# A change to a kernel

A Trainium2 kernel in raw Bass. Each change is traced through the code before it is run; then its result is given, and at the end why.

## The inputs

From the reference program:

~~~python
kernel_name = 'mk_cond_resid_d4_seqx_r4_e9dcd7'
~~~

The reference program's inputs, by name, type and shape:

~~~text
x: float32 [128, 64, 256]
itok_B_0_7: int32 [128]
condB_deltat: float32 [128]
itok_B_0_63: int32 [128]
L0_cond_weight: float32 [8, 256, 256]
L0_cond_bias: float32 [8, 256]
L1_cond_amplitudes: float32 [64]
L1_cond_frequencies: float32 [64]
L2_cond_W: float32 [64, 256, 256]
L2_cond_b: float32 [64, 256]
L3_cond_wi: float32 [1024, 256]
L3_cond_wo: float32 [256, 1024]
L3_cond_common_wi_a: float32 [16, 256]
L3_cond_common_wi_b: float32 [1024, 16]
L3_cond_common_wo_a: float32 [16, 1024]
L3_cond_common_wo_b: float32 [256, 16]
L3_cond_experts_wi_a: float32 [8, 16, 256]
L3_cond_experts_wi_b: float32 [8, 1024, 16]
L3_cond_experts_wo_a: float32 [8, 16, 1024]
L3_cond_experts_wo_b: float32 [8, 256, 16]
~~~

## The kernel

This version passes the check below. Parts that the changes do not touch are left out, as marked.

~~~python
from contextlib import ExitStack
import numpy as np
import concourse.bass as bass
from concourse import mybir
FP32 = mybir.dt.float32
F32R = mybir.dt.float32r
BF16 = mybir.dt.bfloat16
I32 = mybir.dt.int32
ALU = mybir.AluOpType
ACT = mybir.ActivationFunctionType
P = 128
BATCH, SEQ, D = 128, 64, 256
F = 1024
EXPERTS, RANK = 8, 16
CATEGORIES = 64
SPG = 4
GT = SPG * SEQ
GROUPS = BATCH // SPG
TILES = GT // P
HALVES = D // P
FT = F // P
PAIRS = FT // 2
PARTS = 3
PRODUCTS = [(2, 0), (0, 2), (1, 1), (1, 0), (0, 1), (0, 0)]
STACK_ROW = {(2, 0): 0, (1, 0): 16, (0, 0): 32, (1, 1): 64, (0, 1): 80, (0, 2): 96}
# ... lines 26 to 55 stand in the diff
        def sb(name, shape, dtype=FP32, stack=ctx):
            return stack.enter_context(nc.sbuf_tensor(name, shape, dtype))
# ... lines 58 to 71 stand in the diff
        x_sb = sb("x_sb", [P, TILES, D])
        rotation = sb("rotation", [P, 2, GT])
        w2_raw = sb("w2_raw", [P, SPG, HALVES * D])
        factors_stage = sb("factors_stage", [P, SPG, FT + HALVES, 2 * RANK], F32R)
        y2_pair = sb("y2_pair", [P, HALVES, 2, GT], F32R)
        scratch = ExitStack()
        wi_nat = sb("wi_nat", [P, FT, D], FP32, scratch)
        wo_nat = sb("wo_nat", [P, HALVES, F], FP32, scratch)
        w0_nat = sb("w0_nat", [P, EXPERTS, HALVES, D], FP32, scratch)
        ia_nat = sb("ia_nat", [P, D], FP32, scratch)
        ib_nat = sb("ib_nat", [P, FT, P], FP32, scratch)
        oa_nat = sb("oa_nat", [P, F], FP32, scratch)
        ob_nat = sb("ob_nat", [P, HALVES, P], FP32, scratch)
        cia = sb("cia", [RANK, D], FP32, scratch)
        cib_nat = sb("cib_nat", [P, FT, RANK], FP32, scratch)
        coa = sb("coa", [RANK, F], FP32, scratch)
        cob_nat = sb("cob_nat", [P, HALVES, RANK], FP32, scratch)
        cia2 = sb("cia2", [RANK, D], FP32, scratch)
        coa2 = sb("coa2", [RANK, F], FP32, scratch)
        cib_t = sb("cib_t", [RANK, F], FP32, scratch)
        cob_t = sb("cob_t", [RANK, D], FP32, scratch)
        rest = sb("rest", [P, REST_PLACES, 512], FP32, scratch)
        b0_nat = sb("b0_nat", [EXPERTS, D], FP32, scratch)
        b2_nat = sb("b2_nat", [CATEGORIES, D], FP32, scratch)
        index_all = sb("index_all", [CATEGORIES, 2, BATCH], I32, scratch)
        index_f = sb("index_f", [CATEGORIES, 2, BATCH], FP32, scratch)
# ... lines 98 to 108 stand in the diff
        x_parts = sb("x_parts", [P, PARTS, HALVES, GT], BF16)
        x_rest = sb("x_rest", [P, HALVES, GT])
        x_bias = sb("x_bias", [P, HALVES, GT])
        y0 = sb("y0", [P, HALVES, GT])
        y0_cos = sb("y0_cos", [P, HALVES, GT])
        y0_sin = sb("y0_sin", [P, HALVES, GT])
        y1 = sb("y1", [P, HALVES, GT])
        y1_rest = sb("y1_rest", [P, HALVES, GT])
        y1_parts = sb("y1_parts", [P, PARTS, HALVES, GT], BF16)
# ... lines 118 to 123 stand in the diff
        ib_stage = sb("ib_stage", [P, SPG, F], BF16)
        ob_stage = sb("ob_stage", [P, SPG, D], BF16)
        hid_pair = sb("hid_pair", [P, FT, 2, GT], F32R)
        out_sb = sb("out_sb", [P, TILES, D])
        banks = [ctx.enter_context(nc.psum_tensor(f"bank{n}", [P, 512], FP32)) for n in range(8)]
        def halves(bank):
            return bank[:, :].rearrange("p (h t) -> p h t", h=HALVES)
        turn_bank = banks[0]
        front_bank = banks[1]
        hidden_banks = banks[2:6]
        out_bank = banks[6]
        low_bank = banks[7]
        stack_bank = low_bank[0:STACK_ROWS, 0:GT]
# ... lines 137 to 139 left out
        in_rot = sem("in_rot")
        in_ia = sem("in_ia")
        in_oa = sem("in_oa")
        in_lora_b = sem("in_lora_b")
        in_common = sem("in_common")
# ... lines 145 to 151 stand in the diff
        rot_sines = sem("rot_sines")
        rot_angles = sem("rot_angles")
# ... lines 154 to 160 stand in the diff
        pre_full = sem("pre_full")
        pre_high = sem("pre_high")
# ... lines 163 to 171 stand in the diff
        out_stored = sem("out_stored")
        x_turned = sem("x_turned")
        l0_full = sem("l0_full")
# ... lines 175 to 177 left out
        spread1_full = sem("spread1_full")
        spread2_full = sem("spread2_full")
# ... lines 180 to 193 left out
        y1_mid = sem("y1_mid")
        y1_split = sem("y1_split")
        y1_biased = sem("y1_biased")
# ... lines 197 to 204 stand in the diff
            sem(f"stack2_{n}") for n in ("high", "rested", "mid", "done"))
        hid_high = [sem(f"hid_high{k}") for k in range(PAIRS)]
        hid_split = [sem(f"hid_split{k}") for k in range(PAIRS)]
# ... lines 208 to 218 left out
        JOBS = []
# ... lines 220 to 225 left out
        def job(name, n=0):
            return [i for i, (_, *which) in enumerate(JOBS) if which == [name, n]][0]
        THREES = [j for j in range(len(JOBS)) if JOBS[j][0] == SPLIT3]
        RESTS = [sum(JOBS[i][0] != COPY for i in range(j + 1)) for j in range(len(JOBS))]
        MID_LAG, LOW_LAG = 1, 2
        def job_views(j):
            how, name, n = JOBS[j]
            bank = banks[j % 8]
            if name == "w0":
                return bank[:, :], [w0_parts[:, n, q, :] for q in range(PARTS)]
            if name == "ia":
                return (bank[:, 0:256].rearrange("p (h e r) -> p h e r", h=HALVES, e=EXPERTS),
                        [factors[:, :, FT:FT + HALVES, RANK * q:RANK * (q + 1)].rearrange("p e h r -> p h e r")
                         for q in range(2)])
            if name == "oa":
                return (bank[:, :].rearrange("p (k e r) -> p k e r", k=4, e=EXPERTS),
# ... lines 242 to 250 stand in the diff
                return bank[0:RANK, 0:D], (cob_t[:, :],)
            if name == "bias":
                return bank[:, :].rearrange("p (h b) -> p h b", h=2 * HALVES), (bias[:],)
            if name == "wi":
                k, c = n % 2, slice(512 * (n // 2), 512 * (n // 2) + 512)
                return bank[:, :], (wi_hi[:, k, c], wi_lo[:, k, c])
            if name == "wo":
                t = slice(2 * n, 2 * n + 2)
                return bank[:, :].rearrange("p (k d) -> p k d", k=2), (wo_hi[:, t, :], wo_lo[:, t, :])
        SP, SCALAR, VECTOR = mybir.EngineType.SP, mybir.EngineType.Activation, mybir.EngineType.DVE
# ... lines 261 to 268 stand in the diff
                max_val=(EXPERTS, CATEGORIES)[which] - 1,
                skip_runtime_bounds_check_because="VectorE clamped the indices to this range")
# ... lines 271 to 273 left out
        def _(sp):
            def load_w0(e):
                sp.dma_start(w0_nat[:, e], w0[e].rearrange("(h p) d -> p h d", p=P)).then_inc(in_w0[e], 16)
            def load_lora_b(nat, factors, t):
                sp.dma_start(nat[:, t, :].rearrange("p (e r) -> p e r", e=EXPERTS),
                             factors[:, P * t:P * (t + 1), :].rearrange("e p r -> p e r")).then_inc(in_lora_b, 16)
            sp.dma_start(ident[:], identity).then_inc(in_ident, 16)
            load_w0(0)
            for half in range(2):
                t = slice(4 * half, 4 * half + 4)
                sp.dma_start(wi_nat[:, t], wi.rearrange("(t p) d -> p t d", p=P)[:, t]).then_inc(in_wi[half], 16)
            sp.dma_start(index_given[:, 0, :], experts.rearrange("(o b) -> o b", o=1)).then_inc(in_index, 16)
            sp.dma_start(index_given[:, 1, :], cats.rearrange("(o b) -> o b", o=1)).then_inc(in_index, 16)
            load_w0(1)
# ... lines 288 to 295 stand in the diff
            load_w0(3)
            sp.dma_start(index_all[:, 0, :], experts.partition_broadcast(CATEGORIES)).then_inc(in_bias, 16)
            sp.dma_start(index_all[:, 1, :], cats.partition_broadcast(CATEGORIES)).then_inc(in_bias, 16)
            sp.dma_start(b0_nat[:], b0).then_inc(in_bias, 16)
            sp.dma_start(b2_nat[:], b2).then_inc(in_bias, 16)
            load_w0(4)
            load_w0(5)
            sp.dma_start(ia_nat[:], experts_wi_a.rearrange("e r d -> (e r) d")).then_inc(in_ia, 16)
            sp.dma_start(oa_nat[:], experts_wo_a.rearrange("e r f -> (e r) f")).then_inc(in_oa, 16)
# ... lines 305 to 310 left out
            sp.dma_start(x_sb[:], x_rows[0]).then_inc(x_in, 16)
            def load_w2(q, s, category):
                sp.dma_start(w2_raw[:, s, :].rearrange("p (h d) -> p h d", h=HALVES),
                             w2[bass.ds(category, 1)].rearrange("o (h p) d -> p (o h) d", p=P)
                             ).then_inc(w2_in[s], 16)
            def load_rotation(q):
                sp.dma_start(rotation[:], rotation_dram[:, bass.ds(GT * q, GT)].partition_broadcast(P)
                             ).then_inc(rotation_in, 16)
            sp.wait_ge(index_ready, 1)
# ... lines 320 to 330 stand in the diff
            def load_categories(q):
                categories = group_indices(SP, 1, q)
                for s in range(SPG):
                    sp.wait_ge(w2_split[s], q)
                    load_w2(q, s, categories[s])
            def load_factors(q):
                sp.wait_ge(y0_sin_done, q)
                load_rotation(q)
            def store(g):
                sp.wait_ge(out_taken, g + 2)
                sp.dma_start(out_rows[bass.ds(g, 1)].rearrange("o p t d -> p (o t) d"), out_sb[:]
# ... lines 342 to 355 left out
            sp.wait_ge(out_stored, 16 * (GROUPS + 1))
        @block.gpsimd
        def _(pool):
# ... lines 359 to 363 left out
            TWO_PI = 2.0 * np.pi
            ROUND = 1.5 * 2.0 ** 23
            C1 = 6.28125
# ... lines 367 to 372 stand in the diff
            pool.wait_ge(in_rot, 48)
            nc.gpsimd.tensor_tensor(rot[:, 2, :], rot[:, 0, :], dt_sb[:, 0:1].to_broadcast([P, SEQ]), ALU.pow)
            then(nc.gpsimd.tensor_tensor(rot[:, 3, :], rot[:, 1, :], dt_sb[:, 0:1].to_broadcast([P, SEQ]), ALU.mult))
            for at, offset, shift in ((4, 0.0, 0.0), (5, 0.25, 0.5 * np.pi)):
                angle = 8 if at == 4 else 9
                then(nc.gpsimd.tensor_scalar(rot[:, at, :], rot[:, 3, :], float(1.0 / TWO_PI), offset, ALU.mult, ALU.add))
# ... lines 379 to 381 left out
                for piece, to in ((C1, at), (C2, at), (C3, at)):
                    then(nc.gpsimd.tensor_scalar(rot[:, 6, :], rot[:, 7, :], -piece, None, ALU.mult))
# ... lines 384 to 386 left out
                last = nc.gpsimd.tensor_scalar(rot[:, angle, :], rot[:, 6, :], -LIMIT, None, ALU.max)
                if at == 4:
                    then(last)
            last.then_inc(rot_angles, 1)
            pool.wait_ge(in_spread, 16)
            nc.gpsimd.tensor_scalar(spread_sb[:], spread_in[:], ALPHA, 1.0, ALU.mult, ALU.mult).then_inc(spread_ready, 1)
# ... lines 393 to 395 left out
            nc.gpsimd.tensor_tensor(rot[:, 13, :], rot[:, 2, :], rot[:, 10, :], ALU.mult).then_inc(rot_trig, 1)
            def w2_take_high(q):
                for s in range(SPG):
                    pool.wait_ge(w2_high[s], q + 1)
                    nc.gpsimd.tensor_tensor(w2_raw[:, s, :], w2_raw[:, s, :], w2_parts[:, s, 0, :],
                                            ALU.subtract).then_inc(w2_rested[s], 1)
            def w2_take_mid(q):
                for s in range(SPG):
                    pool.wait_ge(w2_mid[s], q + 1)
                    nc.gpsimd.tensor_tensor(w2_parts[:, s, 2, :], w2_raw[:, s, :], w2_parts[:, s, 1, :],
                                            ALU.subtract).then_inc(w2_split[s], 1)
# ... lines 407 to 423 left out
        def _(act):
# ... lines 425 to 428 left out
            for j, (how, name, n) in enumerate(JOBS):
                bank, parts = job_views(j)
                act.wait_ge(pre_full, j + 1)
                nc.scalar.copy(parts[0], bank).then_inc(pre_high, 1)
                for i in THREES:
                    if i + MID_LAG == j or (j == len(JOBS) - 1 and i + MID_LAG > j):
                        act.wait_ge(pre_rest, RESTS[i])
                        nc.scalar.copy(job_views(i)[1][1], job_rest(i)).then_inc(pre_mid, 1)
# ... lines 437 to 446 stand in the diff
            def x_take_mid(q):
                act.wait_ge(x_rested, q + 1)
                nc.scalar.copy(x_parts[:, 1], x_rest[:]).then_inc(x_mid, 1)
            def y1_take_high(q):
                act.wait_ge(y1_done, q + 1)
                nc.scalar.copy(y1_parts[:, 0], y1[:]).then_inc(y1_high, 1)
            def y1_take_mid(q):
                act.wait_ge(y1_rested, q + 1)
                nc.scalar.copy(y1_parts[:, 1], y1_rest[:]).then_inc(y1_mid, 1)
            def y2_take_high(q):
# ... lines 457 to 462 stand in the diff
            def stack_take_mid(q, rested, mid):
                act.wait_ge(rested, q + 1)
                nc.scalar.copy(stack[STACK_MID:STACK_ROWS], stack_rest[STACK_MID:STACK_ROWS]).then_inc(mid, 1)
# ... lines 466 to 469 left out
            def w2_take_high(q, samples=range(SPG)):
                for s in samples:
                    act.wait_ge(w2_in[s], 16 * q + 16)
                    nc.scalar.copy(w2_parts[:, s, 0, :], w2_raw[:, s, :]).then_inc(w2_high[s], 1)
            def w2_take_mid(q, samples=range(SPG)):
                for s in samples:
                    act.wait_ge(w2_rested[s], q + 1)
                    nc.scalar.copy(w2_parts[:, s, 1, :], w2_raw[:, s, :]).then_inc(w2_mid[s], 1)
            def take_out(g):
                act.wait_ge(out_turned, g + 1)
                act.wait_ge(out_stored, 16 * g + 16)
                nc.scalar.copy(out_sb[:], turn_bank[:, :].rearrange("p (t d) -> p t d", t=TILES)
                               ).then_inc(out_taken, 1)
# ... lines 483 to 490 stand in the diff
                if front:
                    x_take_high(m)
                hidden_take_high(g, 0)
                hidden_take_high(g, 1)
                if front:
                    x_take_mid(m)
                hidden_take_high(g, 2)
                hidden_take_high(g, 3)
                if middle:
# ... lines 500 to 515 stand in the diff
            act.wait_ge(pre_rest, RESTS[-1])
            act.wait_ge(pre_low, len(THREES))
            act.wait_ge(index_ready, 1)
            act.sem_inc(out_taken, 1)
            act.sem_inc(out_stored, 16)
            w2_take_high(0, [0, 1])
# ... lines 522 to 547 stand in the diff
            y1_take_mid(1)
            with act.Fori(0, GROUPS - 2) as g:
# ... lines 550 to 553 left out
        def _(dve):
            dve.wait_ge(in_index, 32)
            nc.vector.tensor_scalar(index[:, 0, :], index_given[:, 0, :], 0, EXPERTS - 1, ALU.max, ALU.min)
            nc.vector.tensor_scalar(index[:, 1, :], index_given[:, 1, :], 0, CATEGORIES - 1, ALU.max, ALU.min
# ... lines 558 to 574 stand in the diff
                    bank, parts = job_views(j)
                    dve.wait_ge(pre_high, j + 1)
                if how == SPLIT2:
                    nc.vector.tensor_tensor(parts[1], bank, parts[0], ALU.subtract).then_inc(pre_rest, 1)
                if how == SPLIT3:
                    order = THREES.index(j)
                    if order >= REST_PLACES:
                        dve.wait_ge(pre_low, order - REST_PLACES + 1)
                    nc.vector.tensor_tensor(job_rest(j), bank, parts[0], ALU.subtract).then_inc(pre_rest, 1)
                for i in THREES:
                    if i + LOW_LAG == j or (j == len(JOBS) - 1 and i + LOW_LAG > j):
# ... lines 586 to 594 stand in the diff
                                                 w0_parts[:, bass.ds(experts_of[s], 1)].rearrange("p o k c -> p (o k c)"))
# ... lines 596 to 608 stand in the diff
                    last = nc.vector.tensor_copy(factors_stage[:, s].rearrange("p k r -> p (k r)"),
                                                 factors[:, bass.ds(experts_of[s], 1)].rearrange("p o k r -> p (o k r)"))
                last.then_inc(factors_staged, 1)
            def x_take_rest(q):
                dve.wait_ge(x_high, q + 1)
                nc.vector.tensor_tensor(x_rest[:], halves(turn_bank), x_parts[:, 0], ALU.subtract).then_inc(x_rested, 1)
            def x_add_bias(q):
                b = bias[:, 0:HALVES, bass.ds(SPG * q, SPG)].unsqueeze(3)
# ... lines 617 to 619 left out
            def x_take_low(q):
                dve.wait_ge(x_mid, q + 1)
                nc.vector.tensor_tensor(x_parts[:, 2], x_rest[:], x_parts[:, 1], ALU.subtract).then_inc(x_split, 1)
# ... lines 623 to 631 left out
            def rotate(q):
                dve.wait_ge(rotation_in, 16 * q + 16)
                dve.wait_ge(y0_done, q + 1)
                nc.vector.tensor_tensor(y0_cos[:], y0[:], rotation[:, 0, :].unsqueeze(1).to_broadcast([P, HALVES, GT]),
                                        ALU.mult).then_inc(y0_cos_done, 1)
                nc.vector.tensor_tensor(y0_sin[:], y0[:], rotation[:, 1, :].unsqueeze(1).to_broadcast([P, HALVES, GT]),
                                        ALU.mult).then_inc(y0_sin_done, 1)
            def rotate_sum(q):
                dve.wait_ge(y0_cos_done, q + 1)
                dve.wait_ge(y0_sin_done, q + 1)
                nc.vector.tensor_tensor(y1[:, 0], y0_cos[:, 0], y0_sin[:, 1], ALU.subtract)
                nc.vector.tensor_tensor(y1[:, 1], y0_sin[:, 0], y0_cos[:, 1], ALU.add).then_inc(y1_done, 1)
            def y1_take_rest(q):
                dve.wait_ge(y1_high, q + 1)
                nc.vector.tensor_tensor(y1_rest[:], y1[:], y1_parts[:, 0], ALU.subtract).then_inc(y1_rested, 1)
            def y1_take_low(q):
                dve.wait_ge(y1_mid, q + 1)
                nc.vector.tensor_tensor(y1_parts[:, 2], y1_rest[:], y1_parts[:, 1], ALU.subtract).then_inc(y1_split, 1)
            def low_sum(q, full, summed):
                dve.wait_ge(full, q + 1)
# ... lines 652 to 657 stand in the diff
                                        stack[STACK_MID:STACK_ROWS], ALU.subtract).then_inc(rested, 1)
            def stack_take_low(q, mid, done):
                dve.wait_ge(mid, q + 1)
                nc.vector.tensor_tensor(stack[STACK_LOW:STACK_ROWS], stack_rest[STACK_LOW:STACK_ROWS],
                                        stack[STACK_LOW:STACK_ROWS], ALU.subtract).then_inc(done, 1)
            def l2_sum(q):
                dve.wait_ge(l2_full, q + 1)
                dve.wait_ge(y1_biased, q + 1)
                nc.vector.tensor_tensor(y2[:, bass.ds(q % 2, 1)].rearrange("p o h t -> p (o h) t"),
                                        halves(front_bank), y1_bias[:], ALU.add).then_inc(y2_done, 1)
            def y2_take_low(q):
                dve.wait_ge(y2_high, q + 1)
                nc.vector.tensor_tensor(y2_pair[:, :, 1], y2[:, bass.ds(q % 2, 1)].rearrange("p o h t -> p (o h) t"),
                                        y2_pair[:, :, 0], ALU.subtract).then_inc(y2_split, 1)
# ... lines 672 to 676 left out
            def body(g, middle, front):
# ... lines 678 to 682 left out
                if front:
# ... lines 684 to 687 left out
                if front:
                    stage_w0(group_indices(VECTOR, 0, m))
                if middle:
                    experts_of = group_indices(VECTOR, 0, n)
                    l2_sum(n)
                    y2_take_low(n)
# ... lines 694 to 699 stand in the diff
                    l0_sum(m)
                    rotate(m)
                    rotate_sum(m)
# ... lines 703 to 708 stand in the diff
                    stack_take_rest(n, stack1_high, stack1_rested)
                    stage_ob(experts_of)
                    stack_take_low(n, stack1_mid, stack1_done)
                if front:
                    y1_take_low(m)
            dve.wait_ge(pre_full, len(JOBS))
            dve.wait_ge(pre_high, len(JOBS))
            dve.wait_ge(pre_mid, len(THREES))
            dve.wait_ge(pre_rest, RESTS[-1])
            dve.wait_ge(pre_low, len(THREES))
            experts_of = group_indices(VECTOR, 0, 0)
            stage_w0(experts_of)
            x_take_rest(0)
# ... lines 722 to 754 stand in the diff
            stage_ob(experts_of)
            stack_take_low(0, stack1_mid, stack1_done)
# ... lines 757 to 763 left out
        def _(pe):
            pe.wait_ge(in_ident, 16)
            def free(j):
                if j >= 8:
                    pe.wait_ge(pre_high, j - 7)
# ... lines 769 to 773 left out
            for j, (how, name, n) in enumerate(JOBS):
                bank = banks[j % 8]
# ... lines 776 to 778 left out
                if name == "w0":
                    pe.wait_ge(in_w0[n], 16)
                    for k in range(HALVES):
                        for h in range(HALVES):
                            last = nc.tensor.transpose(bank[:, D * k + P * h:D * k + P * (h + 1)],
                                                       w0_nat[:, n, h, P * k:P * (k + 1)], ident[:])
                if name == "ia":
                    for h in range(HALVES):
                        last = nc.tensor.transpose(bank[:, P * h:P * (h + 1)], ia_nat[:, P * h:P * (h + 1)], ident[:])
                if name == "oa":
                    for i in range(4):
                        t = 4 * n + i
                        last = nc.tensor.transpose(bank[:, P * i:P * (i + 1)], oa_nat[:, P * t:P * (t + 1)], ident[:])
                if name == "ib":
                    for i in range(4):
                        last = nc.tensor.transpose(bank[:, P * i:P * (i + 1)], ib_nat[:, 4 * n + i, :], ident[:])
                if name == "ob":
                    for h in range(HALVES):
                        last = nc.tensor.transpose(bank[:, P * h:P * (h + 1)], ob_nat[:, h, :], ident[:])
                if name == "cib":
                    for i in range(4):
                        last = nc.tensor.transpose(bank[0:RANK, P * i:P * (i + 1)], cib_nat[:, 4 * n + i, :], ident[:])
                if name == "cob":
                    for h in range(HALVES):
                        last = nc.tensor.transpose(bank[0:RANK, P * h:P * (h + 1)], cob_nat[:, h, :], ident[:])
                if name == "bias":
                    pe.wait_ge(hot_done, 1)
                    for layer, (table, rows) in enumerate(((b0_nat, EXPERTS), (b2_nat, CATEGORIES))):
                        for h in range(HALVES):
                            c = BATCH * (HALVES * layer + h)
                            last = nc.tensor.matmul(bank[:, c:c + BATCH], table[0:rows, P * h:P * (h + 1)],
                                                    one_hot[0:rows, layer, :], start=True, stop=True)
                if name == "wi":
                    k, half = n % 2, n // 2
                    pe.wait_ge(in_wi[half], 16)
                    if n == 0:
                        pe.wait_ge(common_scaled, 1)
                        pe.wait_ge(pre_high, job("cob") + 1)
                    nc.tensor.matmul(bank[:, :], cia2[:, P * k:P * (k + 1)], cib_t[:, 512 * half:512 * half + 512],
                                     start=True, stop=True, skip_group_check=True)
                    for i in range(4):
                        last = nc.tensor.matmul(bank[:, P * i:P * (i + 1)], wi_nat[:, 4 * half + i, P * k:P * (k + 1)],
                                                ident[:], start=False, stop=True, skip_group_check=True)
                if name == "wo":
                    for i in range(2):
                        t = 2 * n + i
                        nc.tensor.matmul(bank[:, D * i:D * (i + 1)], coa2[:, P * t:P * (t + 1)], cob_t[:],
                                         start=True, stop=True, skip_group_check=True)
                        for h in range(HALVES):
                            last = nc.tensor.matmul(bank[:, D * i + P * h:D * i + P * (h + 1)],
# ... lines 829 to 850 stand in the diff
                    for h in range(HALVES):
                        last = nc.tensor.transpose(halves(turn_bank)[:, h, P * t:P * (t + 1)],
                                                   x_sb[:, t, P * h:P * (h + 1)], ident[:])
                last.then_inc(x_turned, 1)
            def per_sample(weights, parts, full):
                for h in range(HALVES):
                    for s in range(SPG):
                        count = 0
                        for w_part, a_part in PRODUCTS:
                            for k in range(HALVES):
                                c = D * k + P * h
                                last = nc.tensor.matmul(halves(front_bank)[:, h, SEQ * s:SEQ * (s + 1)],
# ... lines 863 to 866 left out
                last.then_inc(full, 1)
# ... lines 868 to 880 left out
            def low_products(q_tiles, first, pair):
                for s in range(SPG):
                    for k in range(q_tiles):
                        last = nc.tensor.matmul(low_bank[0:2 * RANK, 2 * SEQ * s:2 * SEQ * (s + 1)],
# ... lines 885 to 887 left out
                return last
# ... lines 889 to 891 left out
                low_products(HALVES, FT, y2_pair).then_inc(low1_full, 1)
            def low2(g):
# ... lines 894 to 902 stand in the diff
                    for h in range(HALVES):
                        three(halves(hidden_banks[k])[:, i, :], wi_hi[:, h, P * f:P * (f + 1)],
                              wi_lo[:, h, P * f:P * (f + 1)], y2_pair[:, h, 0, :], y2_pair[:, h, 1, :],
                              start=(i == 0 and h == 0), stop=(h == HALVES - 1))
            def hidden_lora(k):
                for i in range(2):
                    f = 2 * k + i
                    for s in range(SPG):
                        last = nc.tensor.matmul(halves(hidden_banks[k])[:, i, SEQ * s:SEQ * (s + 1)],
                                                ib_stage[0:STACK_ROWS, s, P * f:P * (f + 1)],
                                                stack[0:STACK_ROWS, SEQ * s:SEQ * (s + 1)],
                                                start=False, stop=True, skip_group_check=True)
                last.then_inc(hidden_full[k], 1)
# ... lines 916 to 919 left out
            def out_lora(g):
                pe.wait_ge(stack2_done, g + 1)
                pe.wait_ge(ob_staged, g + 1)
                for h in range(HALVES):
                    for s in range(SPG):
                        last = nc.tensor.matmul(halves(out_bank)[:, h, SEQ * s:SEQ * (s + 1)],
# ... lines 926 to 928 left out
                last.then_inc(out_full, 1)
            def turn_out(g, q):
                pe.wait_ge(y3_done, g + 1)
                pe.wait_ge(x_biased, q + 1)
                for t in range(TILES):
                    for h in range(HALVES):
                        last = nc.tensor.transpose(turn_bank[:, D * t + P * h:D * t + P * (h + 1)],
                                                   y3[:, h, P * t:P * (t + 1)], ident[:])
                last.then_inc(out_turned, 1)
            def body(g, middle, front):
                n, m = g + 1, g + 2
                hidden_base(2)
                if front:
# ... lines 942 to 949 left out
                hidden_lora(3)
                if middle:
# ... lines 952 to 958 stand in the diff
                out_half(1)
                if middle:
                    pe.wait_ge(stack2_rested, g + 1)
                    low1(n)
# ... lines 963 to 992 stand in the diff
            body(GROUPS - 2, True, False)
            body(GROUPS - 1, False, False)
# ... lines 995 to 998 left out
_OUT = ((BATCH, SEQ, D), 'float32')
def kernel(**inputs):
    import concourse.bacc as _bacc
    from concourse.bass_utils import run_bass_kernel_spmd as _run
    nc = _bacc.Bacc("TRN2", target_bir_lowering=False, num_devices=1)
# ... lines 1004 to 1012 stand in the diff
    args.append(nc.dram_tensor("out_0_dram", _OUT[0], FP32, kind="ExternalOutput").ap())
    cond_resid_kernel(nc, *args)
    r = _run(nc, [arrays], core_ids=[0])
    return r.results[0]["out_0_dram"]
~~~

## The check

Each version is built for the chip and then run in the instruction-level simulator with its race detector on. The run must end, and the outputs must be finite and agree with the reference within bounds. A version can fail by a data race, a semaphore race, a deadlock, NaN or inf, wrong values, a read of memory that it has not written, or a refusal by the build. The simulator fills memory that was never written with NaN and refuses most reads of bytes that still belong to an earlier tile. The race detector takes semaphore waits and drains, with what follows from them, as order. Queue order serves between TensorE's matmuls and transposes, except in the row-tile case below; on another engine it does not order a compute instruction's write after an earlier compute instruction's read, whatever the distance. It also counts as data races, when nothing orders them, two engines on one PSUM bank and 32-partition quadrant, reads included; two matmuls from different row tiles of one tiling mode into one bank and quadrant; and two Pool instructions in which different Q7 cores both read or both write the same 16 partitions, the cores being counted from each operand's start partition. A wait on an engine's compute instruction covers its earlier compute instructions. Most reads of SBUF or PSUM bytes last written under another tensor's name are refused, padding included.

## Change 1, to the kernel above

~~~diff
--- before.py
+++ after.py
@@ -26,30 +26,21 @@
 STACK_MID, STACK_LOW, STACK_ROWS = 64, 96, 112
 ALPHA = 2.0
 REST_PLACES = 3
-def place_constants():
-    place = np.zeros((P, PARTS, P), np.float32)
-    for (w_part, _), row in STACK_ROW.items():
-        for r in range(RANK):
-            place[r::RANK, w_part, row + r] = 1.0
-    return place.reshape(P, PARTS * P)
 def spread_constants():
-    spread = np.zeros((2 * RANK, STACK_ROWS), np.float32)
+    spread = np.zeros((4 * RANK, STACK_ROWS), np.float32)
     for row in STACK_ROW.values():
         for r in range(RANK):
             spread[r::RANK, row + r] = 1.0
     return spread
-def small_constants():
-    small = np.zeros((P, 1 + EXPERTS), np.float32)
-    small[:, 0] = np.arange(P)
-    for e in range(EXPERTS):
-        small[RANK * e:RANK * (e + 1), 1 + e] = 1.0
-    return small
+def number_constants():
+    return np.arange(P, dtype=np.float32).reshape(P, 1)
 def cond_resid_kernel(nc, x, experts, delta_t, cats, w0, b0, amplitudes, frequencies, w2, b2, wi, wo,
                       common_wi_a, common_wi_b, common_wo_a, common_wo_b,
                       experts_wi_a, experts_wi_b, experts_wo_a, experts_wo_b,
-                      identity, place, spread, small, out):
+                      identity, spread, numbers, out):
     x_rows = x.rearrange("b s d -> (b s) d").rearrange("(q t p) d -> q p t d", t=TILES, p=P)
     out_rows = out.rearrange("b s d -> (b s) d").rearrange("(q t p) d -> q p t d", t=TILES, p=P)
+    parts_dram = nc.dram_tensor("parts_scratch", (PARTS, EXPERTS * RANK, F + D), BF16, kind="Internal").ap()
     rotation_dram = nc.dram_tensor("rotation_scratch", (2, BATCH * SEQ), FP32, kind="Internal").ap()
     ctx = ExitStack()
     with ctx:
@@ -58,14 +49,13 @@
         def sem(name):
             return ctx.enter_context(nc.semaphore(name))
         ident = sb("ident", [P, P])
-        small_sb = sb("small_sb", [P, 1 + EXPERTS])
+        numbers_sb = sb("numbers_sb", [P, 1])
         wi_hi, wi_lo = (sb(f"wi_{n}", [P, HALVES, F], F32R) for n in ("hi", "lo"))
         wo_hi, wo_lo = (sb(f"wo_{n}", [P, FT, D], F32R) for n in ("hi", "lo"))
         factors = sb("factors", [P, EXPERTS, FT + HALVES, 2 * RANK], F32R)
         w0_parts = sb("w0_parts", [P, EXPERTS, PARTS, HALVES * D], BF16)
-        ib_stack = sb("ib_stack", [P, EXPERTS, F], BF16)
-        ob_stack = sb("ob_stack", [P, EXPERTS, D], BF16)
-        spread_sb = sb("spread_sb", [2 * RANK, STACK_ROWS])
+        lora_stack = sb("lora_stack", [P, EXPERTS, F + D], BF16)
+        spread_sb = sb("spread_sb", [4 * RANK, STACK_ROWS], F32R)
         bias = sb("bias", [P, 2 * HALVES, BATCH])
         index_given = sb("index_given", [1, 2, BATCH], I32)
         index = sb("index", [1, 2, BATCH], I32)
@@ -98,11 +88,8 @@
         one_hot = sb("one_hot", [CATEGORIES, 2, BATCH], FP32, scratch)
         rot = sb("rot", [P, 14, SEQ], FP32, scratch)
         dt_sb = sb("dt_sb", [P, 1], FP32, scratch)
-        spread_in = sb("spread_in", [2 * RANK, STACK_ROWS], FP32, scratch)
-        place_sb = sb("place_sb", [P, PARTS * P], FP32, scratch)
-        put = sb("put", [P, EXPERTS, PARTS * P], BF16, scratch)
-        ib_parts = sb("ib_parts", [P, PARTS, F], BF16, scratch)
-        ob_parts = sb("ob_parts", [P, PARTS, D], BF16, scratch)
+        spread_in = sb("spread_in", [4 * RANK, STACK_ROWS], FP32, scratch)
+        lora_parts = sb("lora_parts", [P, PARTS, F + D], BF16, scratch)
         scratch.close()
         w0_stage = sb("w0_stage", [P, SPG, PARTS, HALVES * D], BF16)
         w2_parts = sb("w2_parts", [P, SPG, PARTS, HALVES * D], BF16)
@@ -118,6 +105,7 @@
         y1_bias = sb("y1_bias", [P, HALVES, GT])
         y2 = sb("y2", [P, 2, HALVES, GT])
         low = sb("low", [2 * RANK, GT])
+        low_pair = sb("low_pair", [4 * RANK, GT], F32R)
         stack_rest = sb("stack_rest", [P, GT])
         stack = sb("stack", [P, GT], BF16)
         y3 = sb("y3", [P, HALVES, GT])
@@ -145,7 +133,7 @@
         in_wi = [sem("in_wi0"), sem("in_wi1")]
         in_wo = sem("in_wo")
         in_bias = sem("in_bias")
-        in_place = sem("in_place")
+        in_numbers = sem("in_numbers")
         in_spread = sem("in_spread")
         in_w0 = [sem(f"in_w0_{i}") for i in range(EXPERTS)]
         rot_step = sem("rot_step")
@@ -154,7 +142,9 @@
         rot_trig = sem("rot_trig")
         rot_saved = sem("rot_saved")
         spread_ready = sem("spread_ready")
-        put_done = sem("put_done")
+        zero_rows = sem("zero_rows")
+        parts_saved = sem("parts_saved")
+        in_stack = sem("in_stack")
         hot_cast = sem("hot_cast")
         hot_done = sem("hot_done")
         common_scaled = sem("common_scaled")
@@ -163,9 +153,6 @@
         pre_rest = sem("pre_rest")
         pre_mid = sem("pre_mid")
         pre_low = sem("pre_low")
-        exp_full = sem("exp_full")
-        exp_act = sem("exp_act")
-        exp_dve = sem("exp_dve")
         x_in = sem("x_in")
         rotation_in = sem("rotation_in")
         w2_in = [sem(f"w2_in{s}") for s in range(SPG)]
@@ -197,8 +184,8 @@
         y2_done = sem("y2_done")
         y2_high = sem("y2_high")
         y2_split = sem("y2_split")
-        low1_summed = sem("low1_summed")
-        low2_summed = sem("low2_summed")
+        low1_summed, low1_high, low1_split = (sem(f"low1_{n}") for n in ("summed", "high", "split"))
+        low2_summed, low2_high, low2_split = (sem(f"low2_{n}") for n in ("summed", "high", "split"))
         stack1_high, stack1_rested, stack1_mid, stack1_done = (
             sem(f"stack1_{n}") for n in ("high", "rested", "mid", "done"))
         stack2_high, stack2_rested, stack2_mid, stack2_done = (
@@ -242,9 +229,9 @@
                         [factors[:, :, 4 * n:4 * n + 4, RANK * q:RANK * (q + 1)].rearrange("p e k r -> p k e r")
                          for q in range(2)])
             if name == "ib":
-                return bank[:, :], [ib_parts[:, q, 512 * n:512 * (n + 1)] for q in range(PARTS)]
+                return bank[:, :], [lora_parts[:, q, 512 * n:512 * (n + 1)] for q in range(PARTS)]
             if name == "ob":
-                return bank[:, 0:D], [ob_parts[:, q, :] for q in range(PARTS)]
+                return bank[:, 0:D], [lora_parts[:, q, F:F + D] for q in range(PARTS)]
             if name == "cib":
                 return bank[0:RANK, :], (cib_t[:, 512 * n:512 * (n + 1)],)
             if name == "cob":
@@ -261,8 +248,6 @@
         def job_rest(j):
             columns = D if JOBS[j][1] == "ob" else 512
             return rest[:, THREES.index(j) % REST_PLACES, 0:columns]
-        def stack_banks(e):
-            return banks[2 + 2 * (e % 2)], banks[3 + 2 * (e % 2)], banks[6 + e % 2]
         def group_indices(engine, which, q):
             _, values = nc.values_load_multi_w_load_instructions(
                 index[0:1, which, bass.ds(SPG * q, SPG)], engines=(engine,), min_val=0,
@@ -288,8 +273,7 @@
             sp.dma_start(dt_sb[:], delta_t.rearrange("(b o) -> b o", o=1)).then_inc(in_rot, 16)
             sp.dma_start(rot[:, 0, :], amplitudes.partition_broadcast(P)).then_inc(in_rot, 16)
             sp.dma_start(rot[:, 1, :], frequencies.partition_broadcast(P)).then_inc(in_rot, 16)
-            sp.dma_start(small_sb[:], small).then_inc(in_place, 16)
-            sp.dma_start(place_sb[:], place).then_inc(in_place, 16)
+            sp.dma_start(numbers_sb[:], numbers).then_inc(in_numbers, 16)
             sp.dma_start(spread_in[:], spread).then_inc(in_spread, 16)
             load_w0(2)
             sp.dma_start(wo_nat[:], wo.rearrange("(t p) f -> p t f", p=P)).then_inc(in_wo, 16)
@@ -320,11 +304,20 @@
             categories = group_indices(SP, 1, 0)
             for s in range(SPG):
                 load_w2(0, s, categories[s])
+            sp.wait_ge(pre_high, job("ob") + 1)
+            sp.wait_ge(pre_mid, len(THREES))
+            sp.wait_ge(pre_low, len(THREES))
+            sp.dma_start(parts_dram.rearrange("q p c -> p q c"), lora_parts[:]).then_inc(parts_saved, 16)
             sp.wait_ge(rot_trig, 1)
             sp.dma_start(rotation_dram[0].rearrange("(b s) -> b s", s=SEQ), rot[:, 12, :]).then_inc(rot_saved, 16)
             sp.dma_start(rotation_dram[1].rearrange("(b s) -> b s", s=SEQ), rot[:, 13, :]).then_inc(rot_saved, 16)
             sp.wait_ge(rot_saved, 32)
             load_rotation(0)
+            sp.wait_ge(parts_saved, 16)
+            sp.wait_ge(zero_rows, 1)
+            for (w_part, _), row in STACK_ROW.items():
+                sp.dma_start(lora_stack[row:row + RANK],
+                             parts_dram[w_part].rearrange("(e r) c -> r e c", r=RANK)).then_inc(in_stack, 16)
             def load_x(q):
                 sp.wait_ge(x_turned, q)
                 sp.dma_start(x_sb[:], x_rows[bass.ds(q, 1)].rearrange("o p t d -> p (o t) d")).then_inc(x_in, 16)
@@ -367,6 +360,7 @@
             C2 = float(np.float32(np.round((TWO_PI - C1) * 2.0 ** 21) / 2.0 ** 21))
             C3 = float(np.float32(TWO_PI - C1 - C2))
             LIMIT = 3.1415925
+            nc.gpsimd.memset(lora_stack[32:64], 0.0).then_inc(zero_rows, 1)
             pool.wait_ge(in_common, 64)
             nc.gpsimd.tensor_scalar(cia2[:], cia[:], ALPHA, 1.0, ALU.mult, ALU.mult)
             nc.gpsimd.tensor_scalar(coa2[:], coa[:], ALPHA, 1.0, ALU.mult, ALU.mult).then_inc(common_scaled, 1)
@@ -437,10 +431,6 @@
             act.wait_ge(rot_angles, 1)
             nc.scalar.activation(rot[:, 10, :], rot[:, 8, :], ACT.Sin)
             nc.scalar.activation(rot[:, 11, :], rot[:, 9, :], ACT.Sin).then_inc(rot_sines, 1)
-            def expert_stacks(e):
-                act.wait_ge(exp_full, e + 1)
-                nc.scalar.copy(ib_stack[:, e, 0:512], stack_banks(e)[0][:, :])
-                nc.scalar.copy(ob_stack[:, e, :], stack_banks(e)[2][:, 0:D]).then_inc(exp_act, 1)
             def x_take_high(q):
                 act.wait_ge(x_turned, q + 1)
                 nc.scalar.copy(x_parts[:, 0], halves(turn_bank)).then_inc(x_high, 1)
@@ -457,6 +447,9 @@
                 act.wait_ge(y2_done, q + 1)
                 nc.scalar.copy(y2_pair[:, :, 0], y2[:, bass.ds(q % 2, 1)].rearrange("p o h t -> p (o h) t")
                                ).then_inc(y2_high, 1)
+            def low_take_high(q, summed, high):
+                act.wait_ge(summed, q + 1)
+                nc.scalar.copy(low_pair[0:2 * RANK], low[:]).then_inc(high, 1)
             def stack_take_high(q, full, high):
                 act.wait_ge(full, q + 1)
                 nc.scalar.copy(stack[0:STACK_ROWS], stack_bank).then_inc(high, 1)
@@ -483,8 +476,8 @@
             def stage_ib(q):
                 experts_of = group_indices(SCALAR, 0, q)
                 for s in range(SPG):
-                    last = nc.scalar.copy(ib_stage[:, s, :],
-                                          ib_stack[:, bass.ds(experts_of[s], 1), :].rearrange("p o c -> p (o c)"))
+                    last = nc.scalar.copy(ib_stage[0:STACK_ROWS, s, :],
+                                          lora_stack[0:STACK_ROWS, bass.ds(experts_of[s], 1), 0:F].rearrange("p o c -> p (o c)"))
                 last.then_inc(ib_staged, 1)
             def body(g, middle, front):
                 n, m = g + 1, g + 2
@@ -500,16 +493,21 @@
                     stage_ib(n)
                     y2_take_high(n)
                 if front:
-                    w2_take_high(n + 1)
+                    w2_take_high(n + 1, [0, 1])
+                low_take_high(g, low2_summed, low2_high)
+                if front:
+                    w2_take_high(n + 1, [2, 3])
                 stack_take_high(g, spread2_full, stack2_high)
                 stack_take_mid(g, stack2_rested, stack2_mid)
                 if front:
                     w2_take_mid(n + 1)
                     y1_take_high(m)
                 if middle:
+                    low_take_high(n, low1_summed, low1_high)
                     stack_take_high(n, spread1_full, stack1_high)
+                take_out(g)
+                if middle:
                     stack_take_mid(n, stack1_rested, stack1_mid)
-                take_out(g)
                 if front:
                     y1_take_mid(m)
             act.wait_ge(pre_full, len(JOBS))
@@ -522,26 +520,19 @@
             x_take_high(0)
             w2_take_high(0, [2, 3])
             x_take_mid(0)
-            expert_stacks(0)
             w2_take_mid(0)
-            expert_stacks(1)
-            expert_stacks(2)
-            expert_stacks(3)
             y1_take_high(0)
             x_take_high(1)
             y1_take_mid(0)
             x_take_mid(1)
-            expert_stacks(4)
-            expert_stacks(5)
             y2_take_high(0)
             w2_take_high(1)
-            expert_stacks(6)
-            expert_stacks(7)
             w2_take_mid(1)
             act.wait_ge(rot_saved, 32)
-            act.wait_ge(exp_full, EXPERTS)
-            act.wait_ge(exp_dve, EXPERTS)
-            act.wait_ge(exp_act, EXPERTS)
+            act.wait_ge(parts_saved, 16)
+            act.wait_ge(spread_ready, 1)
+            act.wait_ge(in_stack, 16 * len(STACK_ROW))
+            low_take_high(0, low1_summed, low1_high)
             stack_take_high(0, spread1_full, stack1_high)
             stack_take_mid(0, stack1_rested, stack1_mid)
             y1_take_high(1)
@@ -558,17 +549,12 @@
                                     ).then_inc(index_ready, 1)
             def index_rows():
                 dve.wait_ge(in_bias, 64)
-                dve.wait_ge(in_place, 32)
+                dve.wait_ge(in_numbers, 16)
                 nc.vector.tensor_copy(index_f[:], index_all[:]).then_inc(hot_cast, 1)
                 dve.wait_ge(hot_cast, 1)
-                nc.vector.tensor_scalar(one_hot[:], index_f[:], small_sb[0:CATEGORIES, 0:1], None, ALU.is_equal
+                nc.vector.tensor_scalar(one_hot[:], index_f[:], numbers_sb[0:CATEGORIES, 0:1], None, ALU.is_equal
                                         ).then_inc(hot_done, 1)
             for j, (how, name, n) in enumerate(JOBS):
-                if (name, n) == ("wi", 0):
-                    dve.wait_ge(in_place, 32)
-                    for e in range(EXPERTS):
-                        last = nc.vector.tensor_scalar(put[:, e, :], place_sb[:], small_sb[:, 1 + e:2 + e], None, ALU.mult)
-                    last.then_inc(put_done, 1)
                 if (name, n) == ("wo", 0):
                     index_rows()
                 if how != COPY:
@@ -586,9 +572,6 @@
                         dve.wait_ge(pre_mid, THREES.index(i) + 1)
                         parts = job_views(i)[1]
                         nc.vector.tensor_tensor(parts[2], job_rest(i), parts[1], ALU.subtract).then_inc(pre_low, 1)
-            def expert_stacks(e):
-                dve.wait_ge(exp_full, e + 1)
-                nc.vector.tensor_copy(ib_stack[:, e, 512:1024], stack_banks(e)[1][:, :]).then_inc(exp_dve, 1)
             def stage_w0(experts_of):
                 for s in range(SPG):
                     last = nc.vector.tensor_copy(w0_stage[:, s].rearrange("p k c -> p (k c)"),
@@ -596,13 +579,13 @@
                 last.then_inc(w0_staged, 1)
             def stage_ob(experts_of):
                 for s in range(SPG):
-                    last = nc.vector.tensor_copy(ob_stage[:, s, :],
-                                                 ob_stack[:, bass.ds(experts_of[s], 1), :].rearrange("p o c -> p (o c)"))
+                    last = nc.vector.tensor_copy(ob_stage[0:STACK_ROWS, s, :],
+                                                 lora_stack[0:STACK_ROWS, bass.ds(experts_of[s], 1), F:F + D].rearrange("p o c -> p (o c)"))
                 last.then_inc(ob_staged, 1)
             def stage_ib(experts_of):
                 for s in range(SPG):
-                    last = nc.vector.tensor_copy(ib_stage[:, s, :],
-                                                 ib_stack[:, bass.ds(experts_of[s], 1), :].rearrange("p o c -> p (o c)"))
+                    last = nc.vector.tensor_copy(ib_stage[0:STACK_ROWS, s, :],
+                                                 lora_stack[0:STACK_ROWS, bass.ds(experts_of[s], 1), 0:F].rearrange("p o c -> p (o c)"))
                 last.then_inc(ib_staged, 1)
             def stage_factors(experts_of):
                 for s in range(SPG):
@@ -652,6 +635,10 @@
                 products = low_bank[0:2 * RANK, :].rearrange("p (s a t) -> p s t a", s=SPG, a=2)
                 nc.vector.tensor_reduce(low[:].rearrange("p (s t) -> p s t", s=SPG), products,
                                         mybir.AxisListType.X, ALU.add).then_inc(summed, 1)
+            def low_take_low(q, high, split):
+                dve.wait_ge(high, q + 1)
+                nc.vector.tensor_tensor(low_pair[2 * RANK:4 * RANK], low[:], low_pair[0:2 * RANK], ALU.subtract
+                                        ).then_inc(split, 1)
             def stack_take_rest(q, high, rested):
                 dve.wait_ge(high, q + 1)
                 nc.vector.tensor_tensor(stack_rest[STACK_MID:STACK_ROWS], stack_bank[STACK_MID:STACK_ROWS],
@@ -694,6 +681,7 @@
                 low_sum(g, low2_full, low2_summed)
                 if middle:
                     stage_factors(experts_of)
+                low_take_low(g, low2_high, low2_split)
                 stack_take_rest(g, stack2_high, stack2_rested)
                 stack_take_low(g, stack2_mid, stack2_done)
                 if front:
@@ -703,6 +691,8 @@
                 if middle:
                     low_sum(n, low1_full, low1_summed)
                 l3_sum(g)
+                if middle:
+                    low_take_low(n, low1_high, low1_split)
                 if front:
                     y1_take_rest(m)
                 if middle:
@@ -722,33 +712,25 @@
             x_add_bias(0)
             x_take_low(0)
             stage_factors(experts_of)
-            expert_stacks(0)
-            expert_stacks(1)
             l0_sum(0)
             rotate(0)
             rotate_sum(0)
-            expert_stacks(2)
-            expert_stacks(3)
             y1_take_rest(0)
             x_take_rest(1)
             y1_take_low(0)
             x_add_bias(1)
             x_take_low(1)
-            expert_stacks(4)
             stage_w0(group_indices(VECTOR, 0, 1))
-            expert_stacks(5)
             l2_sum(0)
             y2_take_low(0)
-            expert_stacks(6)
-            expert_stacks(7)
             dve.wait_ge(rot_saved, 32)
-            dve.wait_ge(exp_full, EXPERTS)
+            dve.wait_ge(parts_saved, 16)
             dve.wait_ge(spread_ready, 1)
-            dve.wait_ge(exp_act, EXPERTS)
-            dve.wait_ge(exp_dve, EXPERTS)
+            dve.wait_ge(in_stack, 16 * len(STACK_ROW))
             stage_ib(experts_of)
             l0_sum(1)
             low_sum(0, low1_full, low1_summed)
+            low_take_low(0, low1_high, low1_split)
             rotate(1)
             rotate_sum(1)
             stack_take_rest(0, stack1_high, stack1_rested)
@@ -829,22 +811,6 @@
                                                     wo_nat[:, h, P * t:P * (t + 1)], ident[:],
                                                     start=False, stop=True, skip_group_check=True)
                 last.then_inc(pre_full, 1)
-            def expert_stacks(e):
-                if e == 0:
-                    pe.wait_ge(put_done, 1)
-                    pe.wait_ge(pre_high, job("ob") + 1)
-                    pe.wait_ge(pre_mid, len(THREES))
-                    pe.wait_ge(pre_low, len(THREES))
-                if e >= 2:
-                    pe.wait_ge(exp_act, e - 1)
-                    pe.wait_ge(exp_dve, e - 1)
-                for bank, parts, columns in zip(stack_banks(e), (ib_parts, ib_parts, ob_parts),
-                                                (slice(0, 512), slice(512, 1024), slice(0, D))):
-                    for part in range(PARTS):
-                        last = nc.tensor.matmul(bank[:, 0:columns.stop - columns.start],
-                                                put[:, e, P * part:P * (part + 1)], parts[:, part, columns],
-                                                start=(part == 0), stop=(part == PARTS - 1))
-                last.then_inc(exp_full, 1)
             def turn_x(q):
                 pe.wait_ge(x_in, 16 * q + 16)
                 for t in range(TILES):
@@ -894,9 +860,9 @@
                 for k in range(PAIRS):
                     pe.wait_ge(hid_split[k], g + 1)
                 low_products(FT, 0, hid_pair).then_inc(low2_full, 1)
-            def spread_low(q, summed, full):
-                pe.wait_ge(summed, q + 1)
-                nc.tensor.matmul(stack_bank, spread_sb[:], low[:], start=True, stop=True).then_inc(full, 1)
+            def spread_low(q, split, full):
+                pe.wait_ge(split, q + 1)
+                nc.tensor.matmul(stack_bank, spread_sb[:], low_pair[:], start=True, stop=True).then_inc(full, 1)
             def hidden_base(k):
                 for i in range(2):
                     f = 2 * k + i
@@ -952,7 +918,7 @@
                     l2(n)
                 low2(g)
                 out_half(0)
-                spread_low(g, low2_summed, spread2_full)
+                spread_low(g, low2_split, spread2_full)
                 if front:
                     pe.wait_ge(y2_done, n + 1)
                     l0(m)
@@ -963,30 +929,22 @@
                 out_lora(g)
                 if middle:
                     hidden_base(0)
-                    spread_low(n, low1_summed, spread1_full)
                 turn_out(g, m if front else GROUPS - 1)
                 if middle:
+                    spread_low(n, low1_split, spread1_full)
                     hidden_base(1)
             pe.wait_ge(pre_high, job("bias") + 1)
             turn_x(0)
-            expert_stacks(0)
-            expert_stacks(1)
             l0(0)
             pe.wait_ge(x_biased, 1)
             turn_x(1)
-            for e in range(2, 6):
-                expert_stacks(e)
             l2(0)
-            expert_stacks(6)
-            expert_stacks(7)
             pe.wait_ge(y2_done, 1)
             l0(1)
-            pe.wait_ge(exp_act, EXPERTS)
-            pe.wait_ge(exp_dve, EXPERTS)
             low1(0)
             hidden_base(0)
             pe.wait_ge(spread_ready, 1)
-            spread_low(0, low1_summed, spread1_full)
+            spread_low(0, low1_split, spread1_full)
             hidden_base(1)
             with pe.Fori(0, GROUPS - 2) as g:
                 body(g, True, True)
@@ -1004,9 +962,8 @@
     arrays, args = {}, []
     given = {name: np.ascontiguousarray(inputs[name]) for name in _INS}
     given["identity"] = np.eye(P, dtype=np.float32)
-    given["place"] = place_constants()
     given["spread"] = spread_constants()
-    given["small"] = small_constants()
+    given["numbers"] = number_constants()
     for name, a in given.items():
         arrays[f"in_{name}_dram"] = a
         args.append(nc.dram_tensor(f"in_{name}_dram", a.shape, mybir.dt.from_np(a.dtype), kind="ExternalInput").ap())
~~~

### Trace

1. Hunks in order.
- Constants: `place` and `small` go, `spread` grows to [64,112], `numbers` [128,1] and `parts_dram` (3,128,1280) bf16 are new.
- Persistent SBUF: `numbers_sb`, `lora_stack` [P,8,1280] bf16 replacing `ib_stack`/`ob_stack`, `spread_sb` now F32R with 64 rows.
- Scratch: `spread_in` 64 rows, `lora_parts` replaces `ib_parts`/`ob_parts`; `place_sb` and `put` go.
- After scratch: `low_pair` [64,256] F32R.
- Semaphores: new `in_numbers`, `zero_rows`, `parts_saved`, `in_stack`, `low*_high`, `low*_split`; `exp_*` and `put_done` go.
- `job_views` points at `lora_parts`; `stack_banks` goes.
- SP: store of `lora_parts` to DRAM, six loads into `lora_stack`.
- Pool: `memset(lora_stack[32:64])`.
- ACT: `low_take_high`; `stage_ib` on rows 0:112; body reordered; prologue waits changed.
- DVE: `numbers_sb`; staging on rows 0:112; `low_take_low`; `expert_stacks` removed.
- PE: `expert_stacks` removed; `spread_low` reads `low_pair`, and in the body moves after `turn_out`.
- Host arguments.

2. Space. `lora_stack` is 8×1280×2 = 20480 B, equal to 16384 + 4096 before. Scratch loses 1536 + 6144 B. `low_pair` adds 1024 B after scratch. Growth is small.

3. Is every row of `lora_stack[0:112]` written before staging? The DMAs write rows 0, 16, 32, 64, 80, 96, each 16 deep. Rows 48:64 come from the memset over 32:64. The overlap on 32:48 is ordered by `sp.wait_ge(zero_rows, 1)`. Readers wait `in_stack` ≥ 96 on both ACT and DVE, the full count of six DMAs. The memset has one operand and no neighbouring Pool instruction on those bytes. Coverage is complete.

4. DRAM round trip. The store waits `pre_high` past the "ob" job, and full `pre_mid` and `pre_low`, so all three parts exist. The loads wait `parts_saved` 16. `"(e r) c -> r e c"` puts rank r on partition row+r and expert e on the free axis, which is what `place` did. Partition is dim 0 on the SBUF side, dtype is bf16 on both sides, so an SP queue may issue it.

5. Does anything overwrite the bytes of `lora_parts` before the store reads them? Scratch offsets in bytes: wi_nat 0, wo_nat 8192, w0_nat 16384, ia 32768, ib 33792, oa 37888, ob 41984, cia 43008, cib_nat 44032, coa 44544, cob_nat 48640, cia2 48768, coa2 49792, cib_t 53888, cob_t 57984, rest 59008, b0 65152, b2 66176, index_all 67200, index_f 68224, one_hot 69248, rot 70272, dt_sb 73856, spread_in about 73860, lora_parts about 74310 to 81990. Later tensors: w0_stage 0, w2_parts 12288, x_parts 24576, x_rest to y1_rest 27648 to 41984, y1_parts to 45056, y1_bias to 47104, y2 to 51200, low 51200, low_pair 52224, stack_rest 53248, stack 54272, y3 54784, ib_stage from 56832 or later, ob_stage 65024, hid_pair 67072 to 83456. Only `hid_pair` or the staging tensors meet `rot`, `spread_in` and `lora_parts`, and both ACT and DVE wait `rot_saved`, `parts_saved` and `spread_ready` before writing those. `low_pair` lies over `coa2`, read by PE jobs covered by `pre_full`. No overlap is left open.

6. Legality of `low_take_low`: both SBUF inputs, `low[:]` and `low_pair[0:32]`, start at partition 0, so the compiler's equal-start rule for inputs in the Trainium skill page "VectorE: DVE Perf Modes" is met. The output starts at partition 32, a quadrant start. The matmul has F32R on both operands, K = 64, and `low_pair` is fully written under its own name: rows 0:32 by ACT, 32:64 by DVE, ordered through `high` then `split`. `spread[r::RANK]` sums four 16-row blocks, high and low of both halves, which equals the earlier sum.

7. Reuse of `low` and `low_pair`, trip g = 0. ACT's `low_take_high(0, low2…)` overwrites rows 0:32, last read by PE `spread_low(0, low1…)` and DVE `low_take_low(0)`. ACT waited `spread1_full` ≥ 1 in `stack_take_high(0)`, and that matmul waited `low1_split`. DVE's `low_sum` rewrites `low` after `stack_take_rest` waited `stack1_high`, which follows the split. The low1 side mirrors this through `spread2_full` and `stack2_high`. Both chains hold for g = 15 as well, and the low2 side for g = 31, counts being g+1 and n+1.

8. `low_bank` and `stack`. `spread_low` waits `split`, which follows `summed`, so DVE's read of bank 7 is over. ACT's `stack_take_high(n)` overwrites `stack` after `spread1_full`, which PE issues after `out_lora(g)`; a wait covers earlier PE instructions. In the last trip `take_out(31)` stands alone. The wait in front of `low2(g)` against the stack1 readers is in lines left out.

9. Deadlock in the body? PE `turn_out(g)` needs `y3_done` from `l3_sum(g)`, which precedes `low_take_low(n)` on DVE and needs only `out_lora(g)`. ACT: `low_take_high(n)` needs `low1_summed`, given before `l3_sum`. `stack_take_high(n)` needs `spread1_full`, after `turn_out`. `take_out(g)` then finds `out_turned` set. PE's later `turn_x` into bank 0 follows `take_out`, which now sits earlier on ACT. No cycle appears. In the prologue SP's new waits depend only on pre-jobs, so `rotate(0)` and the `in_stack` waits get served.

10. Waits removed with PE `expert_stacks(0)`: `put_done`, `pre_high` for "ob", `pre_mid` full, `pre_low` full; later `exp_act`, `exp_dve`. `put_done` came before DVE's "wi" job, so it covered little. `pre_low` full covered DVE up to the last low split. After the change PE still holds `pre_high ≥ job("bias")+1`, that is `pe.wait_ge(pre_high, job("bias") + 1)`, before `turn_x(0)`, which is unchanged and preceded the removed block anyway.

11. Does `l0(0)` into bank 1 still follow the last job readers of bank 1? It consumes `w0_stage` and `x_parts`, produced by DVE after `dve.wait_ge(pre_rest, RESTS[-1])` and `pre_high` full. Its waits are in lines left out; any wait for its own operands brings those along. `low1(0)` on bank 7 and `hidden_base(0)` on bank 2 come after `pe.wait_ge(y2_done, 1)`, a DVE increment after the same full waits. PE's `exp_act` and `exp_dve` waits guarded only banks 2 to 7 against stack copies that no longer exist.

12. Semaphore races. `parts_saved` has one DMA, `in_numbers` one, `zero_rows` one increment, `in_stack` is waited only at 96. Each `low*` semaphore has one incrementing site per group. None is ambiguous.

13. ACT neighbours. `low_take_high` reads `low`, writes `low_pair`; the adjacent `w2_take_high` and `stack_take_high` touch other tensors. ACT `stage_ib(n)` reads `lora_stack` after its own `in_stack` wait, and PE reads `ib_stage[0:STACK_ROWS]` only, all written. The `ob_stage` slice in `out_lora` is left out. DVE `low_take_low` reads `low` written by its own engine, ordered through ACT's `high`.

14. Weighing. No fault was found in the printed lines. The riskiest new access is ACT's overwrite of `low_pair[0:32]` while PE may still read it, closed by `act.wait_ge(full, q + 1)` in `stack_take_high`; next is the reuse of the `lora_parts` bytes, closed by `wait_ge(parts_saved, 16)` on ACT and DVE. Remaining risk lies in a build rule on the F32R operands or the shifted output partition. The version should pass.

Verdict before the run: it passes the check (chance of passing: 70 in 100).

### Result

The version failed with a data race.

~~~text
RaceCondition: Serialization hazard (Pool instruction with Q7 core 0 writing SBUF partitions 32-47 then Pool instruction with Q7 core 2 writing SBUF partitions 32-47): the earlier instruction is Pool instruction #5 and engine Pool is only synchronized with Pool instructions through #4 when the current instruction issues; two Q7 cores both reading, or both writing, the same 16 SBUF partitions at the same time can corrupt data and hang the Pool engine (seen on trn2 hardware). Make the Pool engine wait for the earlier instruction's completion before it issues the current one.
Earlier instruction:
I-288 :  PL Memset out=[dt.bfloat16@lora_stack_set+327680:[[10240, 32], [1, 10240]]] mode=Const constant=0  update:S[zero_rows]++1
Current instruction:
I-293 :  PL TensorTensor wait:S[in_rot]>=48 out=[dt.float32@rot_set+128:[[896, 128], [1, 64]]] in=[dt.float32@rot_set:[[896, 128], [1, 64]], dt.float32@dt_sb_set:[[1, 128], [0, 64]]] op=AluOpType.pow 
~~~

## Trying a fix

The message names a serialization hazard on SBUF partitions 32-47. Pool instruction #5, `nc.gpsimd.memset(lora_stack[32:64], 0.0)`, added by the change, counts its cores from partition 32, so core 0 writes 32-47 and core 1 writes 48-63. The `ALU.pow` instruction writes `rot[:, 2, :]` from partition 0, so core 2 writes 32-47 (and core 3 48-63). The bytes differ, but the 16 partitions are shared. Pool waits only on `in_common` and `in_rot`; its synchronization reaches #4, and `zero_rows` is awaited by SP alone. The repair makes Pool wait for the memset, as the message asks. Directly behind it, the wait covers every later Pool instruction; the zero fill of rows 48-63 stays as it is. The other printed Pool operands start at partition 0.

~~~diff
--- before.py
+++ after.py
@@ -362,4 +362,5 @@
             LIMIT = 3.1415925
             nc.gpsimd.memset(lora_stack[32:64], 0.0).then_inc(zero_rows, 1)
+            pool.wait_ge(zero_rows, 1)
             pool.wait_ge(in_common, 64)
             nc.gpsimd.tensor_scalar(cia2[:], cia[:], ALPHA, 1.0, ALU.mult, ALU.mult)
~~~

With the wait, the memset has completed before `cia2`, `coa2` and `rot` are written, so no two cores can hold partitions 32-63 together. `zero_rows` still gets one increment, and SP's wait for 1 is unchanged. The memset waits for nothing printed, so no cycle is expected. The remaining risk is a fault that this stop hid: F32R operands of `spread_low`, reuse of the scratch bytes, or a removed PE wait. Chance of passing: 85 in 100.

The patched version passed the check.

The run confirms that the awaited memset clears the race and that nothing else stops the check; the patched version was not run on a chip. The patch cures the fault and keeps the whole change. It adds slightly more order than needed: the writes of `cia2` and `coa2`, on partitions 0-15, now also wait. The same wait just before the `ALU.pow` line would spare them that, though no run tested it there.

## Why change 1 failed

The deciding rule comes from the check: two Pool instructions may not have different Q7 cores both reading, or both writing, the same 16 partitions unordered, the cores being counted from each operand's start partition. It concerns partitions, not tensors. The `rot` line stood in the passing kernel, where no such memset preceded it.

The message reports corruption and hangs seen on trn2. The Trainium skill page "GPSIMD Engine Reference" agrees that consecutive Pool instructions are no barrier between cores.

The trace in hindsight. Step 3 went wrong: "The memset has one operand and no neighbouring Pool instruction on those bytes." It tested overlap by bytes, while the printed check counts Pool races by partitions and by cores. The slice `[32:64]` beside the 128-partition write `rot[:, 2, :]` was enough to show the conflict. Step 13 went through ACT and DVE neighbours and never the Pool queue; step 12 counted `zero_rows` without noting that Pool never waits on it.

Step 8's "In the last trip `take_out(31)` stands alone" overstates: the `low2` and `stack2` copies of that trip still run on ACT. The offsets of step 5 recount correctly. Step 9's "SP's new waits depend only on pre-jobs" is too narrow: `zero_rows` comes from Pool's memset and `parts_saved` from SP's own store, though neither makes a cycle. Step 11 credits all of `x_parts` to DVE, while ACT writes its parts 0 and 1; DVE does write part 2. Step 14 placed the remaining risk in a build rule, while the fault lay in printed Pool lines; the patched version passed with the F32R operands and the shifted output partition as they were.

To carry over. When a change adds or moves a Pool instruction, number the Q7 cores from the start partition of each operand and compare them with the Pool instructions before and after it on the same partitions, whatever the tensor. Where different cores both read or both write the same 16 partitions, check that Pool is made to wait for the earlier instruction's completion before it issues the later one; a wait by another engine alone does not do that.
